# Attention head pipeline: the probability-transpose, value-product and copy-out stages of the combined two-layer head loop re-staged across PE and ACT

A Trainium2 kernel in raw Bass, reviewed for correctness before it was run.

## The reference

~~~python
import numpy as np
import jax
import jax.numpy as jnp
def _softmax(x, axis=-1):
    return jax.nn.softmax(x, axis=axis)
def _gelu(x):
    return jax.nn.gelu(x, approximate=True)
def _silu(x):
    return jax.nn.silu(x)
def _sigmoid(x):
    return jax.nn.sigmoid(x)
def _layernorm(x, axis=-1, eps=1e-05):
    m = jnp.mean(x, axis=axis, keepdims=True)
    v = jnp.var(x, axis=axis, keepdims=True)
    return (x - m) / jnp.sqrt(v + eps)
def _scatter_add(tgt, idx, src, axis=0):
    return tgt.at[idx].add(src)
def _segment_sum(src, seg, n):
    return jax.ops.segment_sum(src, seg, n)
kernel_name = 'mk_seq_preln_d2_jaxref_r8_f15361'
def setup_inputs(seed: int=0):
    np.random.seed(seed)
    _w = jnp.asarray
    def _L0_attn_setup():
        import jax, jax.numpy as jnp
        import numpy as np
        B, S, H = (2, 256, 128)
        NQ, NKV, HD, RANK = (16, 4, 64, 8)
        THETA = 10000.0
        LORA_SCALE = 16 / RANK
        ATTN_SCALE = 1.0 / np.sqrt(HD)
        def _lora_proj(x, W, A, Bm):
            return x @ W.T + x @ A.T @ Bm.T * LORA_SCALE
        def _rope(x, cos_h, sin_h):
            x1, x2 = (x[..., ::2], x[..., 1::2])
            return jnp.concatenate([x1 * cos_h - x2 * sin_h, x1 * sin_h + x2 * cos_h], axis=-1)
        def _forward(x, Wq, Wk, Wv, Wo, qA, qB, kA, kB, vA, vB, oA, oB):
            b, s, _ = x.shape
            q = _lora_proj(x, Wq, qA, qB).reshape(b, s, NQ, HD).transpose(0, 2, 1, 3)
            k = _lora_proj(x, Wk, kA, kB).reshape(b, s, NKV, HD).transpose(0, 2, 1, 3)
            v = _lora_proj(x, Wv, vA, vB).reshape(b, s, NKV, HD).transpose(0, 2, 1, 3)
            inv_freq = 1.0 / THETA ** (jnp.arange(0, HD, 2, dtype=jnp.float32) / HD)
            freqs = jnp.arange(s, dtype=jnp.float32)[:, None] * inv_freq[None, :]
            cos_h = jnp.cos(freqs)[None, None]
            sin_h = jnp.sin(freqs)[None, None]
            q = _rope(q, cos_h, sin_h)
            k = _rope(k, cos_h, sin_h)
            rep = NQ // NKV
            k = jnp.repeat(k, rep, axis=1)
            v = jnp.repeat(v, rep, axis=1)
            attn = jax.nn.softmax(jnp.einsum('bhqd,bhkd->bhqk', q, k) * ATTN_SCALE, axis=-1)
            out = jnp.einsum('bhqk,bhkd->bhqd', attn, v)
            out = out.transpose(0, 2, 1, 3).reshape(b, s, NQ * HD)
            return _lora_proj(out, Wo, oA, oB)
        key = jax.random.key(seed)
        ks = jax.random.split(key, 14)
        n = lambda k, shape, s: jax.random.normal(k, shape, jnp.float32) * s
        return {'x': n(ks[0], (B, S, H), 1.0), 'Wq': n(ks[1], (NQ * HD, H), 0.02), 'Wk': n(ks[2], (NKV * HD, H), 0.02), 'Wv': n(ks[3], (NKV * HD, H), 0.02), 'Wo': n(ks[4], (H, NQ * HD), 0.02), 'qA': n(ks[5], (RANK, H), 0.05), 'qB': n(ks[6], (NQ * HD, RANK), 0.05), 'kA': n(ks[7], (RANK, H), 0.05), 'kB': n(ks[8], (NKV * HD, RANK), 0.05), 'vA': n(ks[9], (RANK, H), 0.05), 'vB': n(ks[10], (NKV * HD, RANK), 0.05), 'oA': n(ks[11], (RANK, NQ * HD), 0.05), 'oB': n(ks[12], (H, RANK), 0.05)}
    _L0_attn_in = _L0_attn_setup()
    def _L0_ffn_setup():
        import jax, jax.numpy as jnp
        import numpy as np
        NUM_EXPERTS = 8
        NUM_LANGS = 4
        TOP_K = 2
        D_MODEL = 128
        EXPERT_SIZE = 512
        B, S = (2, 256)
        key = jax.random.key(seed)
        ks = jax.random.split(key, 6)
        def xavier(k, shape, fan_in, fan_out):
            a = float(np.sqrt(6.0 / (fan_in + fan_out)))
            return jax.random.uniform(k, shape, jnp.float32, -a, a)
        return {'x': jax.random.normal(ks[0], (B, S, D_MODEL), jnp.float32), 'router_w': xavier(ks[1], (NUM_EXPERTS, D_MODEL), D_MODEL, NUM_EXPERTS), 'router_b': jnp.zeros((NUM_EXPERTS,), jnp.float32), 'lang_w': xavier(ks[2], (NUM_LANGS, D_MODEL), D_MODEL, NUM_LANGS), 'lang_b': jnp.zeros((NUM_LANGS,), jnp.float32), 'w1': xavier(ks[3], (NUM_EXPERTS, D_MODEL, EXPERT_SIZE), D_MODEL, EXPERT_SIZE), 'b1': jnp.zeros((NUM_EXPERTS, EXPERT_SIZE), jnp.float32), 'w2': xavier(ks[4], (NUM_EXPERTS, EXPERT_SIZE, D_MODEL), EXPERT_SIZE, D_MODEL), 'b2': jnp.zeros((NUM_EXPERTS, D_MODEL), jnp.float32)}
    _L0_ffn_in = _L0_ffn_setup()
    def _L1_attn_setup():
        import jax, jax.numpy as jnp
        import numpy as np
        from math import sqrt
        EMBED = 128
        HEADS = 16
        key = jax.random.key(seed)
        k1, k2, k3, k4, k5 = jax.random.split(key, 5)
        x = jax.random.normal(k1, (2, 256, EMBED), dtype=jnp.float32)
        s = 1.0 / sqrt(EMBED)
        W_qkv = jax.random.normal(k2, (EMBED, 3 * EMBED), dtype=jnp.float32) * s
        b_qkv = jax.random.normal(k3, (3 * EMBED,), dtype=jnp.float32) * 0.01
        W_out = jax.random.normal(k4, (EMBED, EMBED), dtype=jnp.float32) * s
        b_out = jax.random.normal(k5, (EMBED,), dtype=jnp.float32) * 0.01
        return {'x': x, 'W_qkv': W_qkv, 'b_qkv': b_qkv, 'W_out': W_out, 'b_out': b_out}
    _L1_attn_in = _L1_attn_setup()
    def _L1_ffn_setup():
        import jax, jax.numpy as jnp
        import numpy as np
        DIM = 128
        INTER = 64
        E = 32
        TOPK = 4
        GROUPS = 8
        TOPK_GROUPS = 4
        SHARED_INTER = 2 * INTER
        ROUTE_SCALE = 1.0
        B, S = (8, 512)
        def _gate(xf, gw, gb):
            T = xf.shape[0]
            scores = jax.nn.softmax((xf @ gw + gb).astype(jnp.float32), axis=-1)
            original_scores = scores
            scores_g = scores.reshape(T, GROUPS, E // GROUPS)
            group_scores = jnp.sum(jax.lax.top_k(scores_g, 2)[0], axis=-1)
            gidx = jax.lax.top_k(group_scores, TOPK_GROUPS)[1]
            keep = jnp.zeros((T, GROUPS), bool).at[jnp.arange(T)[:, None], gidx].set(True)
            masked = jnp.where(keep[:, :, None], scores_g, -jnp.inf).reshape(T, E)
            indices = jax.lax.top_k(masked, TOPK)[1]
            weights = jnp.take_along_axis(original_scores, indices, axis=1) * ROUTE_SCALE
            return (weights.astype(xf.dtype), indices)
        key = jax.random.key(seed)
        ks = jax.random.split(key, 16)
        def xav(k, shape):
            fan_in, fan_out = (shape[-2], shape[-1])
            lim = np.sqrt(6.0 / (fan_in + fan_out))
            return jax.random.uniform(k, shape, jnp.float32, -lim, lim)
        return {'x': jax.random.normal(ks[0], (B, S, DIM), jnp.float32), 'gw': xav(ks[1], (DIM, E)), 'gb': jnp.zeros((E,), jnp.float32), 'w1': xav(ks[2], (E, DIM, INTER)), 'b1': jnp.zeros((E, INTER), jnp.float32), 'w3': xav(ks[3], (E, DIM, INTER)), 'b3': jnp.zeros((E, INTER), jnp.float32), 'w2': xav(ks[4], (E, INTER, DIM)), 'b2': jnp.zeros((E, DIM), jnp.float32), 'sw1': xav(ks[5], (DIM, SHARED_INTER)), 'sb1': jnp.zeros((SHARED_INTER,), jnp.float32), 'sw3': xav(ks[6], (DIM, SHARED_INTER)), 'sb3': jnp.zeros((SHARED_INTER,), jnp.float32), 'sw2': xav(ks[7], (SHARED_INTER, DIM)), 'sb2': jnp.zeros((DIM,), jnp.float32)}
    _L1_ffn_in = _L1_ffn_setup()
    _d = {'L0_attn_x': _L0_attn_in['x'], 'L0_attn_Wq': _L0_attn_in['Wq'], 'L0_attn_Wk': _L0_attn_in['Wk'], 'L0_attn_Wv': _L0_attn_in['Wv'], 'L0_attn_Wo': _L0_attn_in['Wo'], 'L0_attn_qA': _L0_attn_in['qA'], 'L0_attn_qB': _L0_attn_in['qB'], 'L0_attn_kA': _L0_attn_in['kA'], 'L0_attn_kB': _L0_attn_in['kB'], 'L0_attn_vA': _L0_attn_in['vA'], 'L0_attn_vB': _L0_attn_in['vB'], 'L0_attn_oA': _L0_attn_in['oA'], 'L0_attn_oB': _L0_attn_in['oB'], 'L0_ffn_router_w': _L0_ffn_in['router_w'], 'L0_ffn_router_b': _L0_ffn_in['router_b'], 'L0_ffn_lang_w': _L0_ffn_in['lang_w'], 'L0_ffn_lang_b': _L0_ffn_in['lang_b'], 'L0_ffn_w1': _L0_ffn_in['w1'], 'L0_ffn_b1': _L0_ffn_in['b1'], 'L0_ffn_w2': _L0_ffn_in['w2'], 'L0_ffn_b2': _L0_ffn_in['b2'], 'L1_attn_W_qkv': _L1_attn_in['W_qkv'], 'L1_attn_b_qkv': _L1_attn_in['b_qkv'], 'L1_attn_W_out': _L1_attn_in['W_out'], 'L1_attn_b_out': _L1_attn_in['b_out'], 'L1_ffn_gw': _L1_ffn_in['gw'], 'L1_ffn_gb': _L1_ffn_in['gb'], 'L1_ffn_w1': _L1_ffn_in['w1'], 'L1_ffn_b1': _L1_ffn_in['b1'], 'L1_ffn_w3': _L1_ffn_in['w3'], 'L1_ffn_b3': _L1_ffn_in['b3'], 'L1_ffn_w2': _L1_ffn_in['w2'], 'L1_ffn_b2': _L1_ffn_in['b2'], 'L1_ffn_sw1': _L1_ffn_in['sw1'], 'L1_ffn_sb1': _L1_ffn_in['sb1'], 'L1_ffn_sw3': _L1_ffn_in['sw3'], 'L1_ffn_sb3': _L1_ffn_in['sb3'], 'L1_ffn_sw2': _L1_ffn_in['sw2'], 'L1_ffn_sb2': _L1_ffn_in['sb2']}
    _x0 = _d['L0_attn_x']
    _d['L0_attn_x'] = jax.random.normal(jax.random.fold_in(jax.random.key(seed), 1), (16, 256, 128), dtype=_x0.dtype)
    del _x0
    return _d
def reference(L0_attn_x, L0_attn_Wq, L0_attn_Wk, L0_attn_Wv, L0_attn_Wo, L0_attn_qA, L0_attn_qB, L0_attn_kA, L0_attn_kB, L0_attn_vA, L0_attn_vB, L0_attn_oA, L0_attn_oB, L0_ffn_router_w, L0_ffn_router_b, L0_ffn_lang_w, L0_ffn_lang_b, L0_ffn_w1, L0_ffn_b1, L0_ffn_w2, L0_ffn_b2, L1_attn_W_qkv, L1_attn_b_qkv, L1_attn_W_out, L1_attn_b_out, L1_ffn_gw, L1_ffn_gb, L1_ffn_w1, L1_ffn_b1, L1_ffn_w3, L1_ffn_b3, L1_ffn_w2, L1_ffn_b2, L1_ffn_sw1, L1_ffn_sb1, L1_ffn_sw3, L1_ffn_sb3, L1_ffn_sw2, L1_ffn_sb2):
    def _L0_attn_ref(x, Wq, Wk, Wv, Wo, qA, qB, kA, kB, vA, vB, oA, oB):
        import jax, jax.numpy as jnp
        import numpy as np
        B, S, H = (2, 256, 128)
        NQ, NKV, HD, RANK = (16, 4, 64, 8)
        THETA = 10000.0
        LORA_SCALE = 16 / RANK
        ATTN_SCALE = 1.0 / np.sqrt(HD)
        def _lora_proj(x, W, A, Bm):
            return x @ W.T + x @ A.T @ Bm.T * LORA_SCALE
        def _rope(x, cos_h, sin_h):
            x1, x2 = (x[..., ::2], x[..., 1::2])
            return jnp.concatenate([x1 * cos_h - x2 * sin_h, x1 * sin_h + x2 * cos_h], axis=-1)
        def _forward(x, Wq, Wk, Wv, Wo, qA, qB, kA, kB, vA, vB, oA, oB):
            b, s, _ = x.shape
            q = _lora_proj(x, Wq, qA, qB).reshape(b, s, NQ, HD).transpose(0, 2, 1, 3)
            k = _lora_proj(x, Wk, kA, kB).reshape(b, s, NKV, HD).transpose(0, 2, 1, 3)
            v = _lora_proj(x, Wv, vA, vB).reshape(b, s, NKV, HD).transpose(0, 2, 1, 3)
            inv_freq = 1.0 / THETA ** (jnp.arange(0, HD, 2, dtype=jnp.float32) / HD)
            freqs = jnp.arange(s, dtype=jnp.float32)[:, None] * inv_freq[None, :]
            cos_h = jnp.cos(freqs)[None, None]
            sin_h = jnp.sin(freqs)[None, None]
            q = _rope(q, cos_h, sin_h)
            k = _rope(k, cos_h, sin_h)
            rep = NQ // NKV
            k = jnp.repeat(k, rep, axis=1)
            v = jnp.repeat(v, rep, axis=1)
            attn = jax.nn.softmax(jnp.einsum('bhqd,bhkd->bhqk', q, k) * ATTN_SCALE, axis=-1)
            out = jnp.einsum('bhqk,bhkd->bhqd', attn, v)
            out = out.transpose(0, 2, 1, 3).reshape(b, s, NQ * HD)
            return _lora_proj(out, Wo, oA, oB)
        return _forward(x, Wq, Wk, Wv, Wo, qA, qB, kA, kB, vA, vB, oA, oB)
    def _L0_ffn_ref(x, router_w, router_b, lang_w, lang_b, w1, b1, w2, b2):
        import jax, jax.numpy as jnp
        import numpy as np
        NUM_EXPERTS = 8
        NUM_LANGS = 4
        TOP_K = 2
        D_MODEL = 128
        EXPERT_SIZE = 512
        B, S = (2, 256)
        lang_logits = x @ lang_w.T + lang_b
        lang_probs = jax.nn.softmax(lang_logits, axis=-1)
        lp_pad = jnp.pad(lang_probs, ((0, 0), (0, 0), (0, 1)))
        idx = jnp.arange(NUM_EXPERTS) % NUM_LANGS
        expert_weights = lp_pad[..., idx] + lp_pad[..., idx + 1]
        router_logits = x @ router_w.T + router_b + 0.1 * expert_weights
        router_probs = jax.nn.softmax(router_logits, axis=-1)
        top_p, top_i = jax.lax.top_k(router_probs, TOP_K)
        top_p = top_p / top_p.sum(axis=-1, keepdims=True)
        h = jax.nn.gelu(jnp.einsum('bsd,edh->bseh', x, w1) + b1, approximate=False)
        expert_out = jnp.einsum('bseh,ehd->bsed', h, w2) + b2
        sel = jnp.take_along_axis(expert_out, top_i[..., None], axis=2)
        return (top_p[..., None] * sel).sum(axis=2)
    def _L1_attn_ref(x, W_qkv, b_qkv, W_out, b_out):
        import jax, jax.numpy as jnp
        import numpy as np
        from math import sqrt
        EMBED = 128
        HEADS = 16
        B, N, E = x.shape
        H = HEADS
        d = E // H
        qkv = x @ W_qkv + b_qkv
        q, k, v = jnp.split(qkv, 3, axis=2)
        q = q.reshape(B, N, H, d)
        k = k.reshape(B, N, H, d)
        v = v.reshape(B, N, H, d)
        energy = jnp.einsum('bqhe,bkhe->bqhk', q, k)
        attn = jax.nn.softmax(energy, axis=-1) / sqrt(E)
        out = jnp.einsum('bihv,bvhd->bihd', attn, v)
        out = out.reshape(B, N, E)
        return out @ W_out + b_out
    def _L1_ffn_ref(x, gw, gb, w1, b1, w3, b3, w2, b2, sw1, sb1, sw3, sb3, sw2, sb2):
        import jax, jax.numpy as jnp
        import numpy as np
        DIM = 128
        INTER = 64
        E = 32
        TOPK = 4
        GROUPS = 8
        TOPK_GROUPS = 4
        SHARED_INTER = 2 * INTER
        ROUTE_SCALE = 1.0
        B, S = (8, 512)
        def _gate(xf, gw, gb):
            T = xf.shape[0]
            scores = jax.nn.softmax((xf @ gw + gb).astype(jnp.float32), axis=-1)
            original_scores = scores
            scores_g = scores.reshape(T, GROUPS, E // GROUPS)
            group_scores = jnp.sum(jax.lax.top_k(scores_g, 2)[0], axis=-1)
            gidx = jax.lax.top_k(group_scores, TOPK_GROUPS)[1]
            keep = jnp.zeros((T, GROUPS), bool).at[jnp.arange(T)[:, None], gidx].set(True)
            masked = jnp.where(keep[:, :, None], scores_g, -jnp.inf).reshape(T, E)
            indices = jax.lax.top_k(masked, TOPK)[1]
            weights = jnp.take_along_axis(original_scores, indices, axis=1) * ROUTE_SCALE
            return (weights.astype(xf.dtype), indices)
        shape = x.shape
        xf = x.reshape(-1, DIM)
        T = xf.shape[0]
        weights, indices = _gate(xf, gw, gb)
        cw = jnp.zeros((T, E), xf.dtype).at[jnp.arange(T)[:, None], indices].add(weights)
        def body(y, p):
            w1e, b1e, w3e, b3e, w2e, b2e, we = p
            h = jax.nn.silu(xf @ w1e + b1e) * (xf @ w3e + b3e)
            return (y + we[:, None] * (h @ w2e + b2e), None)
        y0 = jnp.zeros_like(xf)
        y, _ = jax.lax.scan(body, y0, (w1, b1, w3, b3, w2, b2, cw.T))
        z = jax.nn.silu(xf @ sw1 + sb1) * (xf @ sw3 + sb3) @ sw2 + sb2
        return (y + z).reshape(shape)
    x = L0_attn_x
    x = x + _L0_attn_ref(_layernorm(x, axis=-1), L0_attn_Wq, L0_attn_Wk, L0_attn_Wv, L0_attn_Wo, L0_attn_qA, L0_attn_qB, L0_attn_kA, L0_attn_kB, L0_attn_vA, L0_attn_vB, L0_attn_oA, L0_attn_oB)
    x = x + _L0_ffn_ref(_layernorm(x, axis=-1), L0_ffn_router_w, L0_ffn_router_b, L0_ffn_lang_w, L0_ffn_lang_b, L0_ffn_w1, L0_ffn_b1, L0_ffn_w2, L0_ffn_b2)
    x = x + _L1_attn_ref(_layernorm(x, axis=-1), L1_attn_W_qkv, L1_attn_b_qkv, L1_attn_W_out, L1_attn_b_out)
    x = x + _L1_ffn_ref(_layernorm(x, axis=-1), L1_ffn_gw, L1_ffn_gb, L1_ffn_w1, L1_ffn_b1, L1_ffn_w3, L1_ffn_b3, L1_ffn_w2, L1_ffn_b2, L1_ffn_sw1, L1_ffn_sb1, L1_ffn_sw3, L1_ffn_sb3, L1_ffn_sw2, L1_ffn_sb2)
    return x
_drawn_inputs = setup_inputs
def setup_inputs(seed=0):
    import zlib
    import numpy as np
    out = dict(_drawn_inputs(seed))
    spreads = {'L0_ffn_router_b': (0.0, 0.1),
     'L0_ffn_lang_b': (0.0, 2.0),
     'L0_ffn_b1': (0.0, 0.1),
     'L0_ffn_b2': (0.0, 0.1),
     'L1_ffn_gb': (0.0, 0.278),
     'L1_ffn_b1': (0.0, 0.543),
     'L1_ffn_b3': (0.0, 0.584),
     'L1_ffn_b2': (0.0, 0.332),
     'L1_ffn_sb1': (0.0, 0.1),
     'L1_ffn_sb3': (0.0, 0.1),
     'L1_ffn_sb2': (0.0, 0.1)}
    factors = {'L0_attn_Wq': 6.396,
     'L0_attn_Wk': 6.642,
     'L0_attn_qA': 6.319,
     'L0_attn_qB': 7.281,
     'L0_attn_kA': 8.0,
     'L0_attn_kB': 6.633,
     'L1_attn_b_qkv': 34.687,
     'L1_attn_b_out': 4.302}
    for name, (base, spread) in spreads.items():
        noise = np.random.default_rng([zlib.crc32(name.encode()), seed]).standard_normal(out[name].shape)
        drawn = base * np.exp(spread * noise) if base else spread * noise
        out[name] = jnp.asarray(drawn.astype(out[name].dtype))
    for name, factor in factors.items():
        out[name] = (out[name] * factor).astype(out[name].dtype)
    return out
~~~

## The kernel before

This version passed the check below.

Parts that the change does not touch are left out, as marked.

~~~python
from contextlib import ExitStack
import numpy as np
import concourse.bass as bass
from concourse import mybir
F32 = mybir.dt.float32
F32R = mybir.dt.float32r
U32 = mybir.dt.uint32
I32 = mybir.dt.int32
ACT = mybir.ActivationFunctionType
ALU = mybir.AluOpType
AX_X = mybir.AxisListType.X
P = 128
NB, S, D = 16, 256, 128
T = S // P
NQ, NKV, HD = 16, 4, 64
HALF = HD // 2
RANK = 8
LORA_SCALE = 16 / RANK
E0, H0, NLANG = 8, 512, 4
C0 = E0 * H0 // P
NH1, HD1, PAD1 = 16, 8, 32
G1 = NH1 * PAD1 // P
E1, H1 = 32, 64
C1 = E1 * H1 // P + 1
GROUPS, TOPG, TOPK1 = 8, 4, 4
NQKV0 = (NQ + 2 * NKV) * HD
LN_EPS = 1e-5
THETA = 10000.0
FILLS0, FILLS1 = [0, 1, 3, 4, 6, 7, 9], [11, 13, 15, 17]
QKV_ORDER = [(0, 2), (1, 2), (0, 0), (1, 0), (0, 1), (1, 1)]
B_ROUTE0, B_GATE1, B_QKV1, B_OUT1 = 0, 12, 44, 428
B_ALL = B_OUT1 + D
# ... lines 33 to 44 left out
def transformer_layers(nc, a, out):
    with ExitStack() as ctx:
        def sb(name, shape, dt=F32):
            return ctx.enter_context(nc.sbuf_tensor(name, shape, dt))
        wqkv0_h, wqkv0_l = sb("wqkv0_h", [P, NQKV0], F32R), sb("wqkv0_l", [P, NQKV0], F32R)
        wo0 = sb("wo0", [P, NQ // 2, D])
        w1_0h, w1_0l = sb("w1_0h", [P, C0 * P], F32R), sb("w1_0l", [P, C0 * P], F32R)
        w2_0 = sb("w2_0", [P, C0, D])
# ... lines 53 to 71 left out
        xT_h, xT_l = sb("xT_h", [P, 3, S], F32R), sb("xT_l", [P, 3, S], F32R)
        q_stk = sb("q_stk", [P, T, NQ, 2 * HD])
        k_stk = sb("k_stk", [P, T, NKV, 2, 2 * HD])
        v0 = sb("v0", [P, T, NKV, HD])
        qT = sb("qT", [P, NQ, S], F32R)
        kT = sb("kT", [P, NKV, 2, S], F32R)
        nmax = sb("nmax", [P, 4, T])
# ... lines 79 to 93 left out
        ra, rb, *ro = (prob[:, n, :, :].rearrange("p t s -> p (t s)") for n in range(4))
        spread = qT[:, :, :].rearrange("p h s -> p (h s)")[:, NQ * S - (C1 - 1) * P:]
        k_flat = k_stk[:, :, :, :, :].rearrange("p t h a c -> p (t h a c)")
        q_stk1 = k_flat[:, 0:T * NH1 * PAD1].rearrange("p (t h c) -> p t h c", t=T, h=NH1)
# ... lines 98 to 100 left out
        gated = t_flat[:, 512:1536].rearrange("p (n j s) -> p n j s", n=2, j=2)
        lora_a = probT[0:RANK].rearrange("p c k s -> p (c k s)")[:, 0:3 * D + NQ * HD]
        lora_b = k_flat[0:RANK, 0:NQKV0 + D]
        stage_q = q_stk[:, :, :, :].rearrange("p t h d -> p (t h d)")
# ... lines 105 to 107 left out
        bank = [ctx.enter_context(nc.psum_tensor(f"bank{i}", [P, 512], F32)) for i in range(8)]
        w_loaded = ctx.enter_context(nc.semaphore("w_loaded"))
        wqkv0_loaded = ctx.enter_context(nc.semaphore("wqkv0_loaded"))
        stage_loaded = [ctx.enter_context(nc.semaphore(f"stage_loaded{n}")) for n in range(6)]
        high_made = ctx.enter_context(nc.semaphore("high_made"))
        lora_loaded = ctx.enter_context(nc.semaphore("lora_loaded"))
        zeroed = ctx.enter_context(nc.semaphore("zeroed"))
        lora_ready = ctx.enter_context(nc.semaphore("lora_ready"))
        lora_used = ctx.enter_context(nc.semaphore("lora_used"))
        setup_dve = ctx.enter_context(nc.semaphore("setup_dve"))
        y_stored = ctx.enter_context(nc.semaphore("y_stored"))
        spread_loaded = ctx.enter_context(nc.semaphore("spread_loaded"))
        sems = []
        def signal(name):
            sems.append(ctx.enter_context(nc.semaphore(name)))
# ... lines 123 to 155 left out
        probT_psum = signal("probT_psum")
        probT_ready = signal("probT_ready")
        heads_done = signal("heads_done")
        aT0_ready = signal("aT0_ready")
        aT1_ready = signal("aT1_ready")
# ... lines 161 to 186 left out
        loads = [(dst[:], a[name]) for dst, name in (
            (wroute0, "wroute0"), (wgate1, "wgate1"), (b1_0, "b1_0"), (b13, "b13"), (wo1, "wo1"),
            (rope, "rope"), (ident, "ident"), (iota, "iota"), (w2_0, "w2_0"), (w2_1, "w2_1"))]
        n_loads = len(loads) + 5
        n13, fit = C1 * P, 8 * S
        splits = [(w1_0h[:, :], w1_0l[:, :], a["w1_0"], stage_q[:, 0:C0 * P]),
# ... lines 193 to 197 left out
        with nc.Block(no_gpsimd_drain=True) as block:
            @block.sync
            def _(sp):
                sp.dma_start(stage_p[:, 0:NQKV0], a["wqkv0"]).then_inc(wqkv0_loaded, 16)
                for n, (_, _, src, raw) in enumerate(splits):
                    if n == len(splits) - 1:
                        sp.wait_ge(lora_ready, 4)
                    sp.dma_start(raw, src).then_inc(stage_loaded[n], 16)
# ... lines 206 to 229 left out
            def _(pe):
                pe.wait_ge(lora_loaded, 32)
                for j in range(3):
# ... lines 233 to 239 left out
                    mm.then_inc(lora_ready, 1)
                for j in range(NQ // 2):
                    c = 3 * D + j * P
                    mm = pe.matmul(bank[3 + j // 4][:, (j % 4) * D:(j % 4 + 1) * D], lora_a[:, c:c + P],
# ... lines 244 to 269 left out
        def one_turn(x_on, y_on, q_on, x_next=None, y_of=None):
            heads = [(0, h) for h in range(NQ) if x_on] + [(1, h) for h in range(NH1) if y_on]
            first1 = NQ if x_on else 0
            def s_bank(h):
                return bank[(0, 1, 7)[h % 3]]
            with nc.Block(no_gpsimd_drain=True) as block:
# ... lines 276 to 291 left out
                def _(pe):
# ... lines 293 to 307 left out
                            pe.wait_ge(turned_out, n)
                        fill([q_stk[:, t, 2 * n + 2 + j, :] for j in range(2) for t in range(T)]).then_inc(turned, 1)
                    def fill_1(n):
                        stk, g = (k_stk1, q_stk1)[n % 2], n // 2 * 2
                        if n == 0:
                            pe.wait_ge(stacked1, T)
                            if x_on:
                                pe.wait_ge(turned_out, len(FILLS0))
                        else:
                            pe.wait_ge(turned1_out, n)
                        fill([stk[:, t, 4 * (g + j):4 * (g + j) + 4, :].rearrange("p h c -> p (h c)")
                              for j in range(2) for t in range(T)]).then_inc(turned1, 1)
                    def scores0(h, dst):
                        if h >= 2:
                            pe.wait_ge(turned_out, h // 2)
                        kv = h // (NQ // NKV)
                        for t in range(T):
                            q = qT[:, h, t * P:(t + 1) * P]
                            pe.matmul(dst[:, t * S:(t + 1) * S], q, kT[:, kv, 1, :], start=True, stop=False)
                            mm = pe.matmul(dst[:, t * S:(t + 1) * S], q, kT[:, kv, 0, :], start=False, stop=True)
                        return mm
                    def outputs0(h, slot):
                        dst = bank[4 + h // 2 % 2][HD * (h % 2):HD * (h % 2 + 1), 0:S]
                        if h % 2 == 0 and h >= 4:
                            pe.wait_ge(aT0_ready, h // 2 - 1)
                        for k in range(2):
                            mm = pe.matmul(dst, v0[:, k, h // (NQ // NKV), :], probT[:, slot, k, :],
                                           start=(k == 0), stop=(k == 1))
                        return mm
                    def project0(t, pairs):
                        if t == 0:
                            pe.wait_ge(turned_out, len(FILLS0))
                            if y_on:
                                pe.wait_ge(turned1_out, 4)
                            pe.wait_ge(aT0_ready, pairs[-1] + 1)
                        for j in pairs:
                            mm = pe.matmul(bank[6][:, t * D:(t + 1) * D], aT[:, j, t * P:(t + 1) * P],
                                           wo0[:, j, :], start=(j == 0 and t == 0), stop=(j == NQ // 2 - 1),
                                           skip_group_check=True)
                        if t == T - 1 and pairs[-1] == NQ // 2 - 1:
                            mm.then_inc(attn0_psum, 1)
                    def scores1(h, dst):
                        pe.wait_ge(turned1_out, 2 * (h // 8) + 2)
                        rows = slice(PAD1 * (h % 4), PAD1 * (h % 4 + 1))
                        for t in range(T):
                            mm = pe.matmul(dst[:, t * S:(t + 1) * S], qT[rows, h // 4, t * P:(t + 1) * P],
                                           kT[rows, h // 8, h // 4 % 2, :], start=True, stop=True)
                        return mm
                    def outputs1(h, slot):
                        g, j = h // 4, h % 4
                        dst = bank[4 + g % 2][PAD1 * j:PAD1 * (j + 1), 0:S]
                        if j == 0 and g < 2 and x_on:
                            pe.wait_ge(aT0_ready, NQ // 2 - 1 + g)
                        if j == 0 and g >= 2:
                            pe.wait_ge(aT1_ready, g - 1)
                        for k in range(2):
                            mm = pe.matmul(dst, qkv1[:, k, 2 * D + HD1 * h:2 * D + HD1 * h + PAD1], probT[:, slot, k, :],
                                           start=(k == 0), stop=(k == 1), tile_position=(0, PAD1 * j))
                        return mm
                    def router0(i):
                        if i in (3, 4):
                            project0(i - 3, range(0, 4))
                        if i in (5, 6):
                            for t in range(T):
                                project0(t, range(2 * i - 6, 2 * i - 4))
                        if i == 11:
                            turn_xn(1, bank[6])
                        if i == 14:
                            pe.wait_ge(xT_ready[1], 1)
                            for t in range(T):
                                mm = pe.matmul(bank[6][:, 12 * t:12 * t + 12], xT[:, t * P:(t + 1) * P],
                                               wroute0[:, :], start=True, stop=True)
                            mm.then_inc(logits0_psum, 1)
                    def up0(n):
                        if n == 0:
                            pe.wait_ge(xT_ready[1], 1)
                        if n < 2 and y_on:
                            pe.wait_ge(exp_ready, 2 * (len(heads) - 1 + n))
                        if 2 <= n < 4 and y_on:
                            pe.wait_ge(probT_ready, len(heads) - 3 + n)
                        if n >= 4:
                            pe.wait_ge(hid0_ready, 2 * (n - 3))
                        for c in range(2):
                            w = slice((2 * n + c) * P, (2 * n + c + 1) * P)
                            mm = three(bank[n % 4][:, c * S:(c + 1) * S], w1_0h[:, w], w1_0l[:, w],
                                       xT_h[:, 0, :], xT_l[:, 0, :])
                        mm.then_inc(hid0_psum, 1)
                    if y_on and not x_on:
                        for n in range(4):
                            fill_1(n)
                    for i in range(len(heads) + 5 if heads else 0):
                        if i < len(heads):
                            layer, h = heads[i]
                            if i >= 3:
                                pe.wait_ge(exp_ready, 2 * (i - 2))
                            (scores0, scores1)[layer](h, s_bank(i)).then_inc(scores_psum, 1)
                        if 3 <= i < len(heads) + 3:
                            n = i - 3
                            pe.wait_ge(prob_ready, 2 * (n + 1))
                            if n >= 2:
                                pe.wait_ge(probT_ready, n - 1)
                            for t in range(T):
                                for k in range(2):
                                    c = k * S + t * P
                                    tr = pe.transpose(bank[2 + n % 2][:, c:c + P],
                                                      prob[:, n % 4, t, k * P:(k + 1) * P], ident[:, :])
                            tr.then_inc(probT_psum, 1)
                        if i >= 5:
                            layer, h = heads[i - 5]
                            pe.wait_ge(probT_ready, i - 4)
                            (outputs0, outputs1)[layer](h, (i - 5) % 3).then_inc(heads_done, 1)
                        if x_on and i in FILLS0:
                            fill_q0(FILLS0.index(i))
                        if x_on and y_on and i in FILLS1:
                            fill_1(FILLS1.index(i))
                        if x_on and y_on and i >= NQ:
                            router0(i - NQ)
                        if x_on and y_on and i > len(heads) + 1:
                            for n in [0, 1] if i == len(heads) + 2 else [i - len(heads) - 1]:
                                up0(n)
                    if x_on and not y_on:
                        for i in range(NH1):
                            router0(i)
                    def project1():
                        pe.wait_ge(aT1_ready, G1)
                        if x_on:
                            pe.wait_ge(route_in0, 1)
                        for t in range(T):
                            for g in range(G1):
                                mm = pe.matmul(bank[6][:, t * D:(t + 1) * D], aT[:, G1 + g, t * P:(t + 1) * P],
                                               wo1[:, g, :], start=(g == 0), stop=(g == G1 - 1))
                        mm.then_inc(attn1_psum, 1)
                    def router1(e):
                        if e == 2:
                            turn_xn(3, bank[6])
                        if e == 3:
                            pe.wait_ge(xT_ready[3], 1)
                            for t in range(T):
                                mm = pe.matmul(bank[7][:, E1 * t:E1 * (t + 1)], xT[:, t * P:(t + 1) * P],
                                               wgate1[:, :], start=True, stop=True)
                            mm.then_inc(logits1_psum, 1)
                    def down0(e):
                        pe.wait_ge(hid0_ready, 4 * (e + 1))
                        if e >= 2:
                            pe.wait_ge(exp_added, T * (e - 1))
                        for t in range(T):
                            for c in range(4):
                                mm = pe.matmul(bank[4 + e % 2][:, t * D:(t + 1) * D],
                                               hT[:, (e % 2) * 4 + c, t * P:(t + 1) * P], w2_0[:, 4 * e + c, :],
                                               start=(c == 0), stop=(c == 3))
                        mm.then_inc(exp_out, 1)
                    def turn_cw(cw, ready, psum):
                        pe.wait_ge(ready, 1)
                        for t in range(T):
                            tr = pe.transpose(bank[7][:, t * P:(t + 1) * P], cw[:, t, :], ident[:, :])
                        tr.then_inc(psum, 1)
                    if x_on:
                        for e in range(E0):
                            for f in range(2):
                                if 2 * e + f >= 4 or not y_on:
                                    up0(2 * e + f)
                            if e == 0 and y_on:
                                project1()
                            if e >= 1:
                                down0(e - 1)
                            if y_on:
                                router1(e)
                            if e == 4 and q_on:
                                turn_xn(0, bank[6])
                            if e == 5:
                                if y_on:
                                    pe.wait_ge(route_in1, 1)
                                turn_cw(cw0, cw0_ready, cwT0_psum)
                        down0(E0 - 1)
                        if q_on:
                            pe.wait_ge(xT_ready[0], 1)
                        pe.wait_ge(cwT0_ready, 1)
                        for t in range(T):
                            mm = pe.matmul(bank[6][:, t * D:(t + 1) * D], cwT[:, t * P:(t + 1) * P].bitcast(F32),
                                           b2_0[:, :], start=True, stop=True)
                        mm.then_inc(biases0_psum, 1)
                    else:
                        if y_on:
                            project1()
                            router1(2)
                            router1(3)
                        if q_on:
                            turn_xn(0, bank[6])
                    def chunks(n):
                        return [C1 - 1] if n == 0 else [2 * n - 2, 2 * n - 1]
                    def up1(n):
                        if n >= 2:
                            pe.wait_ge(gated_ready, 2 * (n - 2) + 1)
                        for which in range(2):
                            for j, c in enumerate(chunks(n)):
                                w = slice(c * P, (c + 1) * P)
                                mm = three(bank[2 * which + n % 2][:, j * S:(j + 1) * S], w13_h[:, which, w],
                                           w13_l[:, which, w], xT_h[:, 1, :], xT_l[:, 1, :])
                        mm.then_inc(up1_psum, 1)
                    def spread1(n):
                        if n >= 2:
                            pe.wait_ge(hid1_ready, n)
                        for j, c in enumerate(chunks(n)):
                            mm = pe.matmul(bank[4][:, j * S:(j + 1) * S], spread[:, c * P:(c + 1) * P], cwT[:, :],
                                           start=True, stop=True)
                        mm.then_inc(spread_psum, 1)
                    def down1(n):
                        pe.wait_ge(hid1_ready, n + 1)
                        for j, c in enumerate(chunks(n)):
# ... lines 517 to 525 left out
                                if x_on:
                                    pe.wait_ge(exp_added, T * E0)
                            else:
                                pe.wait_ge(rotating, 2 * n)
                                pe.wait_ge(v0_ready, min(n, T))
                            t, j = QKV_ORDER[n]
                            tok, c = slice(t * P, (t + 1) * P), slice(512 * j, 512 * (j + 1))
                            three(bank[5][:, :], xT_h[:, 2, tok], xT_l[:, 2, tok], wqkv0_h[:, c], wqkv0_l[:, c])\
                                .then_inc(qkv0_psum, 1)
                        if x_on and n == 3:
                            turn_xn(2, bank[7])
                        if x_on and n in (4, 5):
                            t = n - 4
                            if t == 0:
                                pe.wait_ge(xT_ready[2], 1)
                            else:
                                pe.wait_ge(qkv1_ready, 1)
                            tok = slice(t * P, (t + 1) * P)
                            three(bank[7][:, 0:3 * D], xT_h[:, 0, tok], xT_l[:, 0, tok], wqkv1_h[:, :],
                                  wqkv1_l[:, :]).then_inc(qkv1_psum, 1)
                    def fill_next(m):
                        if m == 0:
                            pe.wait_ge(stacked0, 2)
                            if x_on:
                                pe.wait_ge(qkv1_ready, 2)
                        else:
                            pe.wait_ge(head_turned_out, m)
                        if m == NKV:
                            pe.wait_ge(stacked0, 4)
                        blocks = [k_stk[:, t, m, part, :] for part in range(2) for t in range(T)] if m < NKV\
                            else [q_stk[:, t, j, :] for j in range(2) for t in range(T)]
                        for j, block_in in enumerate(blocks):
                            tr = pe.transpose(bank[7][:, j * P:(j + 1) * P], block_in, ident[:, :])
                        tr.then_inc(head_turned, 1)
                    if y_on:
                        up1(0)
                        up1(1)
                        beside1(0)
                        turn_cw(cw1, cw1_ready, cwT1_psum)
                        down1(0)
                        pe.wait_ge(cwT1_ready, 1)
                        pe.wait_ge(spread_loaded, y_of * 16 + 16)
                        spread1(1)
                        beside1(1)
                        for n in range(2, 9):
                            up1(n)
                            if q_on and n >= 6:
                                fill_next(2 * n - 12)
                            down1(n - 1)
                            spread1(n)
                            beside1(n)
                            if q_on and n in (6, 7):
                                fill_next(2 * n - 11)
                        down1(8)
                        for t in range(T):
                            mm = pe.matmul(bank[6][:, t * D:(t + 1) * D], cwT[:, t * P:(t + 1) * P].bitcast(F32),
                                           b2_1[:, :], start=False, stop=(t == T - 1), skip_group_check=True)
                        mm.then_inc(down1_done, 1)
                    else:
                        for n in range(9):
                            beside1(n)
                        if q_on:
                            for m in range(NKV + 1):
                                fill_next(m)
                @block.scalar
                def _(act):
                    def exps(h):
                        act.wait_ge(max_ready, h + 1)
                        if h >= 4:
                            act.wait_ge(probT_psum, h - 3)
                        if h >= 4:
                            act.wait_ge(rsum_ready, h - 3)
                        for t in range(T):
                            act.activation(prob[:, h % 4, t, :], s_bank(h)[:, t * S:(t + 1) * S], ACT.Exp,
                                           bias=nmax[:, h % 4, t:t + 1],
                                           accum_out=psums[:, h % 4, t:t + 1]).then_inc(exp_ready, 1)
                    def copy_probT(h):
                        act.wait_ge(probT_psum, h + 1)
                        if h >= 3:
                            act.wait_ge(heads_done, h - 2)
                        act.activation(probT[:, h % 3, :, :].rearrange("p k s -> p (k s)"), bank[2 + h % 2][:, :],
                                       ACT.Copy).then_inc(probT_ready, 1)
                    def copy_turned(n, dst):
                        act.wait_ge(turned, n + 1)
                        act.activation(dst.rearrange("p a s -> p (a s)"), bank[6][:, :], ACT.Copy)\
                            .then_inc(turned_out, 1)
                    def route_exp0(n):
                        act.wait_ge(route_in0, n + 1)
                        z = gate_z[:, :, 0:(NLANG, E0)[n]]
                        act.activation(z, z, ACT.Exp).then_inc(route_exp, 1)
                    for i in range(len(heads) + 6 if heads else 0):
                        if x_on and i - 1 in FILLS0:
                            n = FILLS0.index(i - 1)
                            copy_turned(n, qT[:, 2 * n + 2:2 * n + 4, :])
                        if i < len(heads):
                            exps(i)
                        if 3 <= i < len(heads) + 3:
                            copy_probT(i - 3)
                        if x_on and 6 <= i < NQ + 6 and i % 2 == 0:
                            j = (i - 6) // 2
                            act.wait_ge(heads_done, 2 * j + 2)
                            act.activation(aT[:, j, :], bank[4 + j % 2][:, 0:S], ACT.Copy).then_inc(aT0_ready, 1)
                        i1 = i - first1
                        if y_on and i1 >= 9 and i1 % 4 == 1:
                            g = i1 // 4 - 2
                            act.wait_ge(heads_done, first1 + 4 * g + 4)
                            if x_on and g == 0:
                                act.wait_ge(attn0_psum, 1)
                            act.activation(aT[:, G1 + g, :], bank[4 + g % 2][:, 0:S], ACT.Copy,
                                           scale=float(1 / np.sqrt(D))).then_inc(aT1_ready, 1)
                        if x_on and y_on and i1 in (16, 19):
                            route_exp0((i1 - 16) // 3)
                    if x_on and not y_on:
                        route_exp0(0)
                        route_exp0(1)
                    if x_on:
                        for c in range(C0):
                            act.wait_ge(hid0_psum, c // 2 + 1)
                            if c == 4 and y_on:
                                act.wait_ge(attn1_psum, 1)
                            if c >= 8:
                                act.wait_ge(exp_out, c // 4 - 1)
                            act.activation(hT[:, c % 8, :], bank[c // 2 % 4][:, (c % 2) * S:(c % 2 + 1) * S],
                                           ACT.Gelu, bias=b1_0[:, c:c + 1]).then_inc(hid0_ready, 1)
                            if c == 17 and y_on:
                                act.wait_ge(route_in1, 1)
                                act.activation(gate_z[:, :, :], gate_z[:, :, :], ACT.Exp).then_inc(route_exp1, 1)
                    elif y_on:
                        act.wait_ge(route_in1, 1)
                        act.activation(gate_z[:, :, :], gate_z[:, :, :], ACT.Exp).then_inc(route_exp1, 1)
                    def silus(n):
                        for k in ([0] if n == 0 else [2 * n - 1, 2 * n]):
                            j = 0 if k == 0 else (k + 1) % 2
                            c = C1 - 1 if k == 0 else k - 1
                            act.wait_ge(up1_psum, n + 1)
                            if k >= 2:
                                act.wait_ge(gated_ready, k - 1)
                            act.activation(silu[:, k % 2, :], bank[n % 2][:, j * S:(j + 1) * S], ACT.Silu,
                                           bias=b13[:, 0, c:c + 1]).then_inc(silu_ready, 1)
                    def high_parts(m):
                        t, j = QKV_ORDER[m]
                        if j == 2:
                            act.wait_ge(rotating, 2 * (m + 1))
                            act.activation(v0[:, t, :, :].rearrange("p h d -> p (h d)"), bank[5][:, 256:512],
                                           ACT.Copy).then_inc(v0_ready, 1)
                        act.wait_ge(rotated, m + 1)
                        if j == 2:
                            for half in range(2):
                                hi = act.activation(k_stk[:, t, :, 0, half * HD:(half + 1) * HD].bitcast(F32R),
                                                    ro[m % 2][:, 0:NKV * HD].rearrange("p (h d) -> p h d", d=HD), ACT.Copy)
                        else:
                            hi = act.activation(q_stk[:, t, 8 * j:8 * j + 8, 0:HD].bitcast(F32R),
                                                ro[m % 2][:, :].rearrange("p (h d) -> p h d", d=HD), ACT.Copy)
                        hi.then_inc(high_ready, 1)
                    def copy_first_turned(m):
                        act.wait_ge(head_turned, m + 1)
                        dst = kT[:, m, :, :] if m < NKV else qT[:, 0:2, :]
                        act.activation(dst.rearrange("p a s -> p (a s)"), bank[7][:, :], ACT.Copy)\
                            .then_inc(head_turned_out, 1)
                    for n in range(9):
                        if q_on and n in (7, 8):
                            copy_first_turned(2 * n - 13)
                        if y_on:
                            silus(n)
                        if q_on and n >= 6:
                            copy_first_turned(2 * n - 12)
                        if q_on and 1 <= n < 7:
                            high_parts(n - 1)
                @block.gpsimd
                def _(pool):
                    link = Chain(pool, pool_own).link
                    def refine(s):
                        pool.wait_ge(guessed[s], 1)
                        for n in range(3):
                            link(pool.tensor_tensor(newton[:, :], rstd[:, :], rstd[:, :], ALU.mult))
                            link(pool.tensor_tensor(newton[:, :], newton[:, :], var[:, :], ALU.mult))
                            link(pool.tensor_scalar(newton[:, :], newton[:, :], -0.5, 1.5, ALU.mult, ALU.add))
                            ins = pool.tensor_tensor(rstd[:, :], rstd[:, :], newton[:, :], ALU.mult)
                            if n < 2:
                                link(ins)
                        ins.then_inc(refined[s], 1)
                    if y_on:
                        pool.wait_ge(y_free, 1)
                        pool.tensor_tensor(xres_y[:, :, :], xres_x[:, :, :],
                                           bias[:, B_OUT1:B_OUT1 + D].unsqueeze(1).to_broadcast([P, T, D]),
                                           ALU.add).then_inc(handed, 1)
                    if x_on:
                        refine(1)
                    if y_on:
                        pool.wait_ge(attn1_psum, 1)
                        pool.dma_start(spread, a["spread"]).then_inc(spread_loaded, 16)
                        refine(3)
                    if q_on:
                        refine(0)
# ... lines 720 to 747 left out
                    if q_on:
                        rotate(0)
                        if x_on:
                            refine(2)
                        for m in range(len(QKV_ORDER)):
                            if m + 1 < len(QKV_ORDER):
                                rotate(m + 1)
                            rests(m)
                @block.vector
                def _(dve):
# ... lines 758 to 804 left out
                    def softmax_steps(i, side):
                        if i >= 2:
                            h = i - 2
                            dve.wait_ge(exp_ready, 2 * (h + 1))
                            dve.reciprocal(rsums[:, h % 4, :], psums[:, h % 4, :]).then_inc(rsum_ready, 1)
                        if i < len(heads):
                            dve.wait_ge(scores_psum, i + 1)
                            if i >= 4:
# ... lines 813 to 992 left out
                    def copy_turned1(n):
                        dve.wait_ge(turned1, n + 1)
                        if x_on:
                            dve.wait_ge(scores_psum, NQ // 2)
                        dst = qT[:, n - 1:n + 1, :] if n % 2 else kT[:, n // 2, :, :]
                        dve.tensor_copy(dst.rearrange("p a s -> p (a s)"), bank[6][:, :]).then_inc(turned1_out, 1)
                    def beside_heads(i):
# ... lines 1000 to 1002 left out
                        if x_on and y_on:
                            yield from stack1(i) if i < NQ else route0(i - NQ)
                    if y_on and not x_on:
                        for i in range(8):
                            finish(stack1(i))
                        for n in range(4):
                            copy_turned1(n)
                    for i in range(len(heads) + 2 if heads else 0):
                        softmax_steps(i, beside_heads(i))
                    if x_on and y_on:
                        finish(beside_heads(NQ + 18))
                        finish(beside_heads(NQ + 19))
                    if x_on and not y_on:
                        for i in range(20):
# ... lines 1017 to 1225 left out
def laid_out(i):
# ... lines 1227 to 1249 left out
    return {
# ... lines 1251 to 1253 left out
        "lora_b": cat(halves(i["L0_attn_qB"]).T, halves(i["L0_attn_kB"]).T, i["L0_attn_vB"].T,
                      i["L0_attn_oB"].T),
        "wo0": i["L0_attn_Wo"].T.reshape(NQ // 2, P, D).transpose(1, 0, 2),
        "wroute0": cat(i["L0_ffn_lang_w"].T, i["L0_ffn_router_w"].T),
        "w1_0": i["L0_ffn_w1"].transpose(1, 0, 2).reshape(D, E0 * H0),
# ... lines 1259 to 1273 left out
        "iota": np.tile(np.arange(E1, dtype=f), (P, 1)),
        "spread": spread.reshape(P, -1),
    }
def kernel(**inputs):
# ... lines 1278 to 1281 left out
    for name, v in laid_out({k: np.asarray(v) for k, v in inputs.items()}).items():
        arrays[f"in_{name}"] = np.ascontiguousarray(v)
        aps[name] = nc.dram_tensor(f"in_{name}", v.shape, F32, kind="ExternalInput").ap()
    out = nc.dram_tensor("out", (NB, P, T, D), F32, kind="ExternalOutput").ap()
# ... lines 1286 to 1289 left out
~~~

## The change

The head loop is a software pipeline over PE, DVE and ACT: scores, row maximum, exponential, normalisation, transpose, copy to SBUF, value product and copy-out. The change moves the transpose and everything after it one trip later, so that PE meets a head's normalised probabilities with more slack and waits less on DVE. PE and ACT each run one more trip. The copy-outs into `aT` and the first four expert up-projections move by the same trip.

~~~diff
--- before.py
+++ after.py
@@ -394,16 +394,16 @@
                         mm.then_inc(hid0_psum, 1)
                     if y_on and not x_on:
                         for n in range(4):
                             fill_1(n)
-                    for i in range(len(heads) + 5 if heads else 0):
+                    for i in range(len(heads) + 6 if heads else 0):
                         if i < len(heads):
                             layer, h = heads[i]
                             if i >= 3:
                                 pe.wait_ge(exp_ready, 2 * (i - 2))
                             (scores0, scores1)[layer](h, s_bank(i)).then_inc(scores_psum, 1)
-                        if 3 <= i < len(heads) + 3:
-                            n = i - 3
+                        if 4 <= i < len(heads) + 4:
+                            n = i - 4
                             pe.wait_ge(prob_ready, 2 * (n + 1))
                             if n >= 2:
                                 pe.wait_ge(probT_ready, n - 1)
                             for t in range(T):
@@ -411,20 +411,20 @@
                                     c = k * S + t * P
                                     tr = pe.transpose(bank[2 + n % 2][:, c:c + P],
                                                       prob[:, n % 4, t, k * P:(k + 1) * P], ident[:, :])
                             tr.then_inc(probT_psum, 1)
-                        if i >= 5:
-                            layer, h = heads[i - 5]
-                            pe.wait_ge(probT_ready, i - 4)
-                            (outputs0, outputs1)[layer](h, (i - 5) % 3).then_inc(heads_done, 1)
+                        if i >= 6:
+                            layer, h = heads[i - 6]
+                            pe.wait_ge(probT_ready, i - 5)
+                            (outputs0, outputs1)[layer](h, (i - 6) % 3).then_inc(heads_done, 1)
                         if x_on and i in FILLS0:
                             fill_q0(FILLS0.index(i))
                         if x_on and y_on and i in FILLS1:
                             fill_1(FILLS1.index(i))
                         if x_on and y_on and i >= NQ:
                             router0(i - NQ)
-                        if x_on and y_on and i > len(heads) + 1:
-                            for n in [0, 1] if i == len(heads) + 2 else [i - len(heads) - 1]:
+                        if x_on and y_on and i > len(heads) + 2:
+                            for n in [0, 1] if i == len(heads) + 3 else [i - len(heads) - 2]:
                                 up0(n)
                     if x_on and not y_on:
                         for i in range(NH1):
                             router0(i)
@@ -612,22 +612,22 @@
                     def route_exp0(n):
                         act.wait_ge(route_in0, n + 1)
                         z = gate_z[:, :, 0:(NLANG, E0)[n]]
                         act.activation(z, z, ACT.Exp).then_inc(route_exp, 1)
-                    for i in range(len(heads) + 6 if heads else 0):
+                    for i in range(len(heads) + 7 if heads else 0):
                         if x_on and i - 1 in FILLS0:
                             n = FILLS0.index(i - 1)
                             copy_turned(n, qT[:, 2 * n + 2:2 * n + 4, :])
                         if i < len(heads):
                             exps(i)
-                        if 3 <= i < len(heads) + 3:
-                            copy_probT(i - 3)
-                        if x_on and 6 <= i < NQ + 6 and i % 2 == 0:
-                            j = (i - 6) // 2
+                        if 4 <= i < len(heads) + 4:
+                            copy_probT(i - 4)
+                        if x_on and 7 <= i < NQ + 7 and i % 2 == 1:
+                            j = (i - 7) // 2
                             act.wait_ge(heads_done, 2 * j + 2)
                             act.activation(aT[:, j, :], bank[4 + j % 2][:, 0:S], ACT.Copy).then_inc(aT0_ready, 1)
                         i1 = i - first1
-                        if y_on and i1 >= 9 and i1 % 4 == 1:
+                        if y_on and i1 >= 10 and i1 % 4 == 2:
                             g = i1 // 4 - 2
                             act.wait_ge(heads_done, first1 + 4 * g + 4)
                             if x_on and g == 0:
                                 act.wait_ge(attn0_psum, 1)
~~~

## The check

The check is the build for the chip, then a run in the instruction-level simulator with its race detector on. The run must end, and the outputs must be finite and agree with the reference within bounds. The ways it can end:

A. it passes
B. a data race: two accesses to the same memory (SBUF, PSUM or DRAM) that nothing orders, a PSUM bank conflict among them
C. a semaphore race: a wait that different increments can meet, or an increment or clear that is not ordered with a wait and can change what the wait sees
D. deadlock or hang: instructions wait on each other for ever, whether the build finds the cycle, the simulator stops, or the run times out
E. NaN or inf turns up in an output or on the way
F. wrong values: finite, but they differ from the reference by more than the check allows
G. a read of memory that was never written or still holds another tile's data, or an access out of bounds
H. the build refuses the kernel: no space, an operand or instruction that the hardware rules do not allow, or a check of the builder such as low-precision accumulation
I. the chip stops the program with an error

## The review, before the run

The most dangerous result would be a cycle between PE, ACT and DVE, because `prob` has four slots and the transpose now comes four trips after the scores.

**`prob`, 4 slots.** `exps(h)` waits `probT_psum, h - 3`, so head h-4 must be transposed. That transpose now sits in PE trip h, where it was in trip h-1.
- Before it, trip h runs `scores(h)`, which needs `exp_ready, 2 * (h - 2)`, that is `exps(h-3)`.
- The transpose itself needs `prob_ready` of head h-4, from DVE step h-2. It also needs `probT_ready` up to `copy_probT(h-6)`, from ACT trip h-2.
- Nothing there needs `exps(h)`, so there is no cycle. The slack is gone but the order holds.

**`probT`, 3 slots.** `copy_probT(h)` waits `heads_done, h - 2`. At ACT trip i this is head i-7, whose product is in PE trip i-1. The product of head i-6 waits `probT_ready, i - 5` and reads slot `(i - 6) % 3`, which matches `h % 3`.

**Banks 2 and 3.** Transpose n waits for the copy of n-2, unchanged. `up0(2)` and `up0(3)` wait `probT_ready` 31 and 32.

**Loop ends, 32 heads.** PE runs trips 0..37, with transposes in 4..35 and products in 6..37. ACT runs 0..38. `up0` gets n = 0,1 at trip 35, 2 at 36 and 3 at 37, so all four run once. With 16 heads PE ends at trip 21 and ACT at 22.

**`aT` copies.** Layer 0 fires at i = 7, 9, ..., 21, giving j = 0..7. `heads_done, 2 * j + 2` is met in PE trip 2j+7. Layer 1 fires at i1 = 10, 14, 18, 22, giving g = 0..3. The last is trip 38, the final ACT trip, and needs the product of PE trip 37. In the y-only turn, i1 = 22 is also the last trip.

**Banks 4 and 5.**
- `outputs0(h)` in trip h+6 needs pair h//2-2, copied in ACT trip h+3.
- `outputs1` for g = 0,1 needs `aT0_ready` 7 and 8 at PE trips 22 and 26. Those copies are in ACT trips 19 and 21.
- g = 2,3 at trips 30 and 34 need the copies of trips 26 and 30.

**`project0`, the place that deserves the least trust.** Its trips did not move, but its inputs did. `router0(6)` in PE trip 22 waits `aT0_ready` 8, now from ACT trip 21. That trip needs `exps(21)`, hence the maximum of DVE step 21, and the product of head 15 in PE trip 21. All precede PE trip 22's end. The DVE wait on `attn0_psum` is not shown. The old version already needed head 19's normalisation, from step 21, before this signal, so a wait placed earlier would probably have hung there too. The g = 0 copy over `aT[:, 4]` comes in ACT trip 26 behind `attn0_psum`.

**Fills.** ACT trip 7 starts with `copy_turned(4)`, which releases `fill_q0(5)` in PE trip 7. `exps(7)` needs transpose 3, earlier in that same PE trip.

**Routing.** `route_exp0` stays at ACT trips 32 and 35. Trip 32 comes after all exponentials. Trip 35 now holds `copy_probT(31)`, which needs DVE step 33. The old order also had that copy before the second exponential, so DVE's dependence is the same.

**Score banks 0, 1, 7.** `scores(i)` waits for `exps(i-3)`. `up0(0)` and `up0(1)` wait `exp_ready` 62 and 64, the last users of banks 0 and 1.

**Late reuse.** The rotary scratch over `prob` and the `spread` load over `qT` follow later PE signals, after all heads.

Each semaphore in the change has one incrementing engine and an unchanged total. Shapes, dtypes and arithmetic do not change.

Chances: A 92%, B 2%, C 0.5%, D 4%, E 0.3%, F 0.5%, G 0.4%, H 0.2%, I 0.1%.

Forecast: A.

## The result

The version passed the check.

## Which parts matter

Each of these was run through the same check:

- the change without its part at lines 398 to 398 (from `for i in range(len(heads) + 5 if heads else 0):`) of the kernel before: deadlocked ("DeadlockException: Deadlock detected! / simulate(): machine quiescent with 65 timeline(s) still parked — deadlock: /   core 0 I-1147: parked on SemWait { wait: SyncWait { sync_type: semaphore, id: 165, ant_name: Some("heads_done"), wait_mode: sem_ge_imm, wait_value: Some(16), wait_reg: None }, receive_overhead_ns: 8 }")
- the change without its part at lines 404 to 405 (from `if 3 <= i < len(heads) + 3:`) of the kernel before: passed the check
- the change without its part at lines 415 to 418 (from `if i >= 5:`) of the kernel before: was refused by the build ("IndexError: list index out of range /   line 1286, in kernel: transformer_layers(nc, aps, out) /   line 1221, in transformer_layers: one_turn(x_on=True, y_on=False, q_on=True, x_next=1)")

## Why

The change moves three linked stages by one trip. It holds because the moved stages wait on absolute counts that, where the increments are printed, one engine raises in head order, and because the new order closes no cycle. The trip number only decides where in each engine's stream a stage stands.

**Loop bound and product.** With `range(len(heads) + 6 if heads else 0)` and `if i >= 6:`, a 16-head turn runs PE trips 0..21 and issues products for heads 0..15 in trips 6..21. `heads_done` reaches 16.

- With the old bound, PE ends at trip 20, whose product is head 14, so the count stops at 15. ACT's copy-out j = 7, in ACT trip 21, waits `heads_done, 2 * j + 2` = 16. Its holder, head 15's product, would come after PE's last trip and is never issued. The run without that part stopped with a park on `heads_done` at `wait_value: Some(16)`, which fits this wait.
- With the old product lines and the new bound, trip 21 asks for `heads[i - 5]`, which is `heads[16]` of 16. The build ended in "IndexError: list index out of range" in the call with `x_on=True, y_on=False`. That run shows the bound and the index must move together. It does not show that a product five trips behind its scores is itself unsafe.

**The transpose.** The run that left it at `i - 3` also passed, so its later place is not needed for correctness. At either place these three waits are among those that guard its data:

- `prob_ready, 2 * (n + 1)` for its input;
- `probT_ready, n - 1` for banks 2 and 3;
- `probT_psum, h - 3` in `exps(h)` before a `prob` slot is refilled.

At the new place, transpose h-4 stands in PE trip h after `scores(h)`. From ACT those scores need `exps(h-3)` and, in layer 0, `turned_out` copies that stand in earlier ACT trips, so `exps(h)` waiting for this transpose closes no cycle in the PE and ACT lines printed.

**`probT` and banks 4 and 5.** `copy_probT(h)` waits `heads_done, h - 2`, so the product of head h-3, the last reader of that slot, is done. `outputs0` waits `aT0_ready, h // 2 - 1` before it writes a bank again. `outputs1` waits `aT0_ready` or `aT1_ready` before it reuses a bank.

**ACT's last trip.** The layer-1 copy-outs fall at i1 = 10, 14, 18, 22. In a 32-head turn the last is ACT trip 38, which exists only because the loop is now `len(heads) + 7`. With the old bound and the new condition, `aT1_ready` would stop at 3 while `project1` waits for `G1` = 4. That slip was not run.

**`up0`.** The shifted test gives n = 0,1 at PE trip 35, 2 at 36 and 3 at 37. Left unshifted in the longer loop, trip 37 would issue `up0(4)`, and the expert loop would issue it again. That is one increment of `hid0_psum` too many, so ACT's later waits could pass early (not run).

**`project0`.** PE trip 22 waits `aT0_ready` 8, from ACT trip 21. That trip's copy needs head 15's product, which is in PE trip 21, so the holder stands earlier.

**What stays open.** The DVE lines are mostly left out. That its side work closes no cycle rests on the pass of the whole kernel. No run left out any ACT part or the `up0` part alone, and nothing measures whether PE waits less.

## On a chip

The page "PSUM — Partial Sum Buffer" of the Trainium skill says that two engines in one bank and 32-partition quadrant at once are not arbitrated: the run ends with an error status and may hold wrong data. The moved stages in banks 2 to 5 therefore rely on the chip on the same semaphores that passed here. Whether the later stages save time is shown by nothing above.

## The review in hindsight

The forecast was right. The step that decided it was the pair of counts: PE trips against products ("products in 6..37") and ACT copy-outs against the final trip ("The last is trip 38, the final ACT trip"). Two of the three runs with a part left out failed on this arithmetic, once in the bound and once in the index. The check that the holders it placed stand earlier in their own streams then spoke against a cycle where lines are printed.

One phrase is loose. "The slack is gone" suggests that the transpose cannot go any later. But ACT trip h already depends on PE trip h, because `exps(h)` waits `max_ready, h + 1` and that maximum needs `scores(h)`. The move only shifts the dependence to a later point in the same trip. By the printed PE and ACT lines, a cycle through the scores alone would need the transpose seven trips behind them, because `scores(i)` waits for `exps(i-3)` and `exps(n+4)` waits for transpose n. Other waits close a cycle sooner: `fill_q0(5)` in PE trip 7 waits for `copy_turned(4)`, which stands in ACT behind `exps(6)`, and that waits for transpose 2, which six trips behind its scores would be in PE trip 8 (not run).

## What to carry to other kernels

When a stage of a hand-built pipeline moves by a trip, recount the loop bound and every index that drains it for each head count used: here a bound one short gave a deadlock, and an unmoved index gave an IndexError. Then place each waiter and its holder in their engines' streams and look for a cycle. Where the waits are absolute counts, a stage may sit at more than one trip: the run with the transpose left in its old trip passed too.
